# A change to a kernel

A Trainium2 kernel in raw Bass. Each change is traced through the code before it is run; then its result is given, and at the end why.

## The inputs

The reference program's inputs, by name, type and shape:

~~~text
x: float32 [32, 128, 2048]
cond_128: float32 [32, 128]
fside_S_0: float32 [128]
L0_cond_weight: float32 [128, 32, 9]
L0_cond_c_weight: float32 [128, 128]
L1_cond_W0: float32 [128, 128]
L1_cond_b0: float32 [128]
L1_cond_W1: float32 [128, 128]
L1_cond_b1: float32 [128]
L1_cond_W2: float32 [128, 8]
L1_cond_b2: float32 [8]
L1_cond_weight: float32 [8, 128, 128, 1]
L1_cond_bias_k: float32 [8, 128]
L2_cond_weight: float32 [128, 32, 9]
L2_cond_c_weight: float32 [128, 128]
L3_cond_W0: float32 [128, 128]
L3_cond_b0: float32 [128]
L3_cond_W1: float32 [128, 128]
L3_cond_b1: float32 [128]
L3_cond_W2: float32 [128, 8]
L3_cond_b2: float32 [8]
L3_cond_weight: float32 [8, 128, 128, 1]
L3_cond_bias_k: float32 [8, 128]
~~~

## The kernel

This version passes the check below. Lines that stand in the diff are not repeated here, as marked.

~~~python
from contextlib import ExitStack
# ... lines 2 to 10 stand in the diff
G = 4
CG = P // G
K = 9
PH = P // CG
N = L // PH
NE = 8
REACH = 3
# ... lines 18 to 23 stand in the diff
        def sb(name, shape, dt=F32):
            return ctx.enter_context(nc.sbuf_tensor(name, shape, dt))
        def sem(name):
            return ctx.enter_context(nc.semaphore(name))
        cond_t = sb("cond_t", [P, NB])
# ... lines 29 to 34 stand in the diff
        w2 = [sb(f"w2_{l}", [P, NE]) for l in range(2)]
        b0 = [sb(f"b0_{l}", [P, 1]) for l in range(2)]
# ... lines 37 to 42 stand in the diff
        top = [sb(f"top{l}", [NB, 1]) for l in range(2)]
        expo = [sb(f"expo{l}", [NB, NE]) for l in range(2)]
        total = [sb(f"total{l}", [NB, 1]) for l in range(2)]
        att = [sb(f"att{l}", [NB, NE]) for l in range(2)]
        att_diag = [sb(f"att_diag{l}", [NB, NB, NE]) for l in range(2)]
# ... lines 48 to 101 stand in the diff
            def load_x(b, s):
                sp.dma_start(x_in[s][:], t["x"][bass.ds(b, 1), :, :].rearrange("b c l -> (b c) l")
                             ).then_inc(x_loaded[s], 16)
            def move_x(i, s):
# ... lines 106 to 122 stand in the diff
                    for s in range(NS):
                        move_x(i + 1, s)
                for s in range(NS):
                    b = sample(i, s)
# ... lines 127 to 138 stand in the diff
            for s in range(NS):
# ... lines 140 to 155 stand in the diff
                half, n = NE // 2, 1
                while half:
                    pool.wait_ge(pool_step, done + n)
# ... lines 159 to 342 stand in the diff
    by_group = w.reshape(G, CG, CG, K)
    for p in range(PH):
        for q in range(PH):
            for m in range(REACH):
                tap = PH * (m - 1) + p - q + K // 2
                if 0 <= tap < K:
                    t[p, :, :, q, m, :] = by_group[:, :, :, tap].transpose(2, 0, 1)
    return t.reshape(P, G, PH, REACH, CG)
def kernel(**inputs):
    import numpy as np
    import concourse.bacc as bacc
    from concourse.bass_utils import run_bass_kernel_spmd
    a = {k: np.asarray(v) for k, v in inputs.items()}
    lay = {"x": a["x"], "cond_t": a["cond_128"].T, "fside": a["fside_S_0"].reshape(P, 1),
           "eye": np.eye(P, dtype=np.float32)}
# ... lines 358 to 369 stand in the diff
         for k, v in lay.items()}
    out = nc.dram_tensor("out", (NB, P, L), F32, kind="ExternalOutput").ap()
    build(nc, t, out)
    r = run_bass_kernel_spmd(nc, [{f"in_{k}": v for k, v in lay.items()}], core_ids=[0])
    return r.results[0]["out"]
~~~

## The check

Each version is built for the chip and then run in the instruction-level simulator with its race detector on. The run must end, and the outputs must be finite and agree with the reference within bounds. A version can fail by a data race, a semaphore race, a deadlock, NaN or inf, wrong values, a read of memory that it has not written, or a refusal by the build. The simulator fills memory that was never written with NaN and refuses most reads of bytes that still belong to an earlier tile.

## Change 1, to the kernel above

~~~diff
--- before.py
+++ after.py
@@ -2,9 +2,12 @@
 import concourse.bass as bass
 from concourse import mybir
 F32 = mybir.dt.float32
+F16 = mybir.dt.float16
+I32 = mybir.dt.int32
 ALU = mybir.AluOpType
 ACT = mybir.ActivationFunctionType
 AX = mybir.AxisListType
+MAX = bass.bass_isa.ReduceOp.max
 P = 128
 NB = 32
 L = 2048
@@ -18,6 +21,18 @@
 NS = 2
 PAIRS = NB // NS
 MOVES = PH * G
+HI, LO = 0, 1
+PASSES = ((HI, HI), (HI, LO), (LO, HI))
+EXPONENT = 0x7F800000
+VALUE_TOP = 2.0 ** 14
+WEIGHT_TOP = 2.0 ** 13
+TINY = 2.0 ** -60
+S_X, S_MIX0, S_CONV1, S_MIX1, S_OUT, S_MORE = 0, 1, 2, 3, 4, 5
+NSC = S_MORE + G - 1
+B_CONV = (0, 2)
+B_MIX0 = (1, 4, 5, 6)
+B_MIX1 = 3
+NBIAS = NSC - 1
 def build(nc, t, out):
     ctx = ExitStack()
     with ctx:
@@ -29,6 +44,7 @@
         eye = sb("eye_sb", [P, P])
         fside = sb("fside_sb", [P, 1])
         toep = [sb(f"toep{l}", [P, G, PH, REACH, CG]) for l in range(2)]
+        conv_rows = [sb(f"conv_rows{l}", [P, CG * K]) for l in range(2)]
         cw_t = [sb(f"cw_t{l}", [P, P]) for l in range(2)]
         w0 = [sb(f"w0_{l}", [P, P]) for l in range(2)]
         w1 = [sb(f"w1_{l}", [P, P]) for l in range(2)]
@@ -37,6 +53,7 @@
         b1 = [sb(f"b1_{l}", [P, 1]) for l in range(2)]
         b2 = [sb(f"b2_{l}", [NB, NE]) for l in range(2)]
         experts = [sb(f"experts{l}", [P, NE, P]) for l in range(2)]
+        expert_rows = sb("expert_rows", [P, NE, P])
         bias_k = [sb(f"bias_k{l}", [NE, P]) for l in range(2)]
         hid = [sb(f"hid{l}", [P, 2, NB]) for l in range(2)]
         logit = [sb(f"logit{l}", [NB, NE]) for l in range(2)]
@@ -48,54 +65,89 @@
         att_t = [sb(f"att_t{l}", [NE, NB]) for l in range(2)]
         ones = sb("ones", [NB, P])
         att_all = [sb(f"att_all{l}", [P, NB, NE]) for l in range(2)]
-        biases = sb("biases", [P, NB, 3 + G])
-        bias_now = [sb(f"bias_now{s}", [P, 3 + G]) for s in range(NS)]
+        eye_scaled = [sb(f"eye_scaled{l}", [P, P]) for l in range(2)]
+        toep_half = [sb(f"toep_half{l}", [P, 2, G, PH, REACH, CG], F16) for l in range(2)]
+        biases = sb("biases", [P, NB, NBIAS])
+        row_top = sb("row_top", [P, NE])
+        toep_max = sb("toep_max", [P, 2])
+        stats = sb("stats", [P, 9])
+        stats_all = sb("stats_all", [P, 9])
+        weight_scale = sb("weight_scale", [P, 4])
+        weight_undo = sb("weight_undo", [P, 4])
+        grow = sb("grow", [P, NSC])
+        shift = sb("shift", [P, NSC])
         x_in = [sb(f"x_in{s}", [P, L]) for s in range(NS)]
-        x_ph = [sb(f"x_ph{s}", [P, PH, N]) for s in range(NS)]
-        conv_in = [[sb(f"conv_in{l}_{s}", [P, G, N + 2]) for s in range(NS)] for l in range(2)]
-        mix_in = [[sb(f"mix_in{l}_{s}", [P, PH, N]) for s in range(NS)] for l in range(2)]
+        x_max = [sb(f"x_max{s}", [P, 1]) for s in range(NS)]
+        x_seen = [sb(f"x_seen{s}", [P, 1]) for s in range(NS)]
+        x_all = [sb(f"x_all{s}", [P, 1]) for s in range(NS)]
+        bound = [sb(f"bound{s}", [P, NSC]) for s in range(NS)]
+        power = [sb(f"power{s}", [P, NSC]) for s in range(NS)]
+        scale = [sb(f"scale{s}", [P, NSC]) for s in range(NS)]
+        factor = [sb(f"factor{s}", [P, 4]) for s in range(NS)]
+        affine_next = [sb(f"affine_next{s}", [P, 4 + NBIAS]) for s in range(NS)]
+        affine = [sb(f"affine{s}", [P, 4 + NBIAS]) for s in range(NS)]
+        x_ph = [sb(f"x_ph{s}", [P, 2, PH, N], F16) for s in range(NS)]
+        conv_in = [[sb(f"conv_in{l}_{s}", [P, 2, G, N + 2], F16) for s in range(NS)] for l in range(2)]
+        mix_in = [[sb(f"mix_in{l}_{s}", [P, 2, PH, N], F16) for s in range(NS)] for l in range(2)]
+        value = [sb(f"value{s}", [P, 4, N]) for s in range(NS)]
         y_out = [sb(f"y_out{s}", [P, L]) for s in range(NS)]
         prod = [sb(f"prod{l}", [P, NE, P]) for l in range(2)]
-        mat = [[sb(f"mat{l}_{s}", [P, P]) for s in range(NS)] for l in range(2)]
+        mat = [sb(f"mat{l}", [P, P]) for l in range(2)]
+        mat_half = [[sb(f"mat_half{l}_{s}", [P, 2, P], F16) for s in range(NS)] for l in range(2)]
         banks = [ctx.enter_context(nc.psum_tensor(f"bank{i}", [P, N], F32)) for i in range(8)]
-        loads = []
-        loads.append((cond_t, t["cond_t"]))
+        load_toep = [(toep[0], t["toep0"]), (eye, t["eye"])]
+        load_router = [(cond_t, t["cond_t"])]
         for l in range(2):
-            loads += [(w0[l], t[f"w0_{l}"]), (b0[l], t[f"b0_{l}"]), (w1[l], t[f"w1_{l}"]),
-                      (b1[l], t[f"b1_{l}"]), (w2[l], t[f"w2_{l}"]), (b2[l], t[f"b2_{l}"]),
-                      (bias_k[l], t[f"bias_k{l}"]), (cw_t[l], t[f"cw_t{l}"])]
-        loads += [(eye, t["eye"]), (fside, t["fside"])]
-        for l in range(2):
-            loads += [(toep[l], t[f"toep{l}"]), (experts[l], t[f"experts{l}"])]
-        ALL = 16 * len(loads)
-        consts = sem("consts")
+            load_router += [(w0[l], t[f"w0_{l}"]), (b0[l], t[f"b0_{l}"]), (w1[l], t[f"w1_{l}"]),
+                            (b1[l], t[f"b1_{l}"]), (w2[l], t[f"w2_{l}"]), (b2[l], t[f"b2_{l}"]),
+                            (bias_k[l], t[f"bias_k{l}"]), (cw_t[l], t[f"cw_t{l}"])]
+        load_router += [(fside, t["fside"])]
+        load_rest = [(experts[0], t["experts0"]), (toep[1], t["toep1"]), (experts[1], t["experts1"]),
+                     (conv_rows[0], t["conv_rows0"]), (conv_rows[1], t["conv_rows1"]),
+                     (expert_rows, t["expert_rows"])]
+        toep_loaded = sem("toep_loaded")
+        router_loaded = sem("router_loaded")
+        rest_loaded = sem("rest_loaded")
+        TOEP, ROUTER, REST = 16 * len(load_toep), 16 * len(load_router), 16 * len(load_rest)
         x_loaded = [sem(f"x_loaded{s}") for s in range(NS)]
+        x_max_ready = sem("x_max_ready")
+        x_all_ready = sem("x_all_ready")
+        x_scale_ready = sem("x_scale_ready")
+        x_high = sem("x_high")
         x_split = sem("x_split")
         x_moved = [sem(f"x_moved{s}") for s in range(NS)]
-        conv_done = [sem(f"conv_done{l}") for l in range(2)]
-        mix_done = [sem(f"mix_done{l}") for l in range(2)]
-        mix_in_ready = [sem(f"mix_in_ready{l}") for l in range(2)]
-        conv1_in_ready = sem("conv1_in_ready")
+        affine_ready = sem("affine_ready")
+        product = [sem(f"product{k}") for k in range(4)]
+        valued = [sem(f"valued{k}") for k in range(3)]
+        split = [sem(f"split{k}") for k in range(3)]
         y_ready = sem("y_ready")
         y_stored = [sem(f"y_stored{s}") for s in range(NS)]
         mat_ready = [sem(f"mat_ready{l}") for l in range(2)]
         pool_step = sem("pool_step")
         dve_step = sem("dve_step")
-        act_step = sem("act_step")
-        s_z = sem("mlp_product")
-        s_h = sem("hidden_ready")
-        s_att = sem("att_stage")
-        s_pe = sem("setup_product")
-        setup_dve = sem("setup_dve")
-        bias_ready = sem("bias_ready")
+        ones_ready = sem("ones_ready")
+        borders_zero = sem("borders_zero")
+        toep_max_ready = sem("toep_max_ready")
+        toep_max_all = sem("toep_max_all")
+        toep_ready = sem("toep_ready")
+        stats_ready = sem("stats_ready")
+        stats_reduced = sem("stats_reduced")
+        att_all_ready = sem("att_all_ready")
+        router_product = sem("router_product")
+        router_hidden = sem("router_hidden")
+        logit_ready = sem("logit_ready")
+        exp_ready = sem("exp_ready")
+        att_ready = sem("att_ready")
+        att_t_ready = sem("att_t_ready")
+        spread_product = sem("spread_product")
+        conv_bias_product = sem("conv_bias_product")
+        mix_bias_product = sem("mix_bias_product")
         def sample(i, s):
             return i * NS + s
-        def bias(s, col):
-            return bias_now[s][:, col:col + 1]
-        def each_pair(eng, body):
-            with eng.Fori(0, PAIRS - 1) as i:
-                body(i, False)
-            body(PAIRS - 1, True)
+        def repeats(i):
+            return not isinstance(i, int) or i > 0
+        def layer_input(k, s):
+            return conv_in[1][s][:, :, :, 1:N + 1] if k == 1 else mix_in[k // 2][s][:]
         block = ctx.enter_context(nc.Block())
         @block.sync
         def _(sp):
@@ -106,17 +158,17 @@
                 sp.wait_ge(x_split, sample(i, s) + 1)
                 for p in range(PH):
                     for g in range(G):
-                        sp.dma_start(conv_in[0][s][CG * p:CG * (p + 1), g, 1:N + 1],
-                                     x_ph[s][CG * g:CG * (g + 1), p, :]).then_inc(x_moved[s], 16)
+                        sp.dma_start(conv_in[0][s][CG * p:CG * (p + 1), :, g, 1:N + 1],
+                                     x_ph[s][CG * g:CG * (g + 1), :, p, :]).then_inc(x_moved[s], 16)
             for s in range(NS):
                 load_x(s, s)
-            for dst, src in loads:
-                sp.dma_start(dst[:], src).then_inc(consts, 16)
-            sp.wait_ge(setup_dve, 1)
+            for dst, src in load_toep:
+                sp.dma_start(dst[:], src).then_inc(toep_loaded, 16)
+            for dst, src in load_rest:
+                sp.dma_start(dst[:], src).then_inc(rest_loaded, 16)
+            sp.wait_ge(borders_zero, 1)
             for s in range(NS):
                 move_x(0, s)
-            for s in range(NS):
-                sp.wait_ge(x_split, s + 1)
                 load_x(NS + s, s)
             def pair(i, last):
                 if not last:
@@ -127,12 +179,9 @@
                     sp.wait_ge(y_ready, PH * (b + 1))
                     sp.dma_start(out[bass.ds(b, 1), :, :].rearrange("b c l -> (b c) l"), y_out[s][:]
                                  ).then_inc(y_stored[s], 16)
-            def body(i, last):
-                pair(i, last)
             with sp.Fori(0, PAIRS - 2) as i:
                 pair(i, False)
                 for s in range(NS):
-                    sp.wait_ge(x_split, sample(i + 1, s) + 1)
                     load_x(sample(i + 2, s), s)
             pair(PAIRS - 2, False)
             pair(PAIRS - 1, True)
@@ -140,16 +189,16 @@
                 sp.wait_ge(y_stored[s], 16 * PAIRS)
         @block.gpsimd
         def _(pool):
-            nc.gpsimd.memset(ones[:], 1.0).then_inc(pool_step, 1)
-            pool.wait_ge(s_att, 6)
-            pool.wait_ge(consts, ALL)
-            STEPS = 4
-            def mix_matrix(l, i, s, first):
-                b = sample(i, s)
-                done = (b * 2 + l) * STEPS + 1
-                if not first:
-                    pool.wait_ge(mix_done[l], PH * (b - NS + 1))
-                if s or not first:
+            SUMS = 5
+            def all_reduce(i, s):
+                b = sample(i, s)
+                pool.wait_ge(x_max_ready, b + 1)
+                nc.gpsimd.tensor_tensor(x_seen[s][:], x_max[s][:], x_max[s][:], ALU.max)
+                nc.gpsimd.partition_all_reduce(x_all[s][:], x_max[s][:], P, MAX).then_inc(x_all_ready, 1)
+            def mix_matrix(l, i, s):
+                b = sample(i, s)
+                done = (b * 2 + l) * SUMS
+                if s or repeats(i):
                     pool.wait_ge(mat_ready[l], b)
                 weight = att_all[l][:, bass.ds(b, 1), :].rearrange("p b k -> p (b k)").unsqueeze(2).broadcast_to([P, NE, P])
                 nc.gpsimd.tensor_tensor(prod[l][:], experts[l][:], weight, ALU.mult).then_inc(pool_step, 1)
@@ -159,184 +208,342 @@
                     nc.gpsimd.tensor_tensor(prod[l][:, 0:half, :], prod[l][:, 0:half, :],
                                             prod[l][:, half:2 * half, :], ALU.add).then_inc(pool_step, 1)
                     half, n = half // 2, n + 1
+                if repeats(i):
+                    pool.wait_ge(product[2 * l + 1], PH * (b - NS + 1))
                 pool.wait_ge(pool_step, done + n)
-                nc.gpsimd.tensor_tensor(mat[l][s][:], prod[l][:, 0, :], eye[:], ALU.add
+                nc.gpsimd.tensor_tensor(mat_half[l][s][:, HI, :], prod[l][:, 0, :], eye_scaled[l][:], ALU.add)
+                nc.gpsimd.tensor_tensor(mat[l][:], prod[l][:, 0, :], eye_scaled[l][:], ALU.add).then_inc(pool_step, 1)
+                pool.wait_ge(pool_step, done + n + 1)
+                nc.gpsimd.tensor_tensor(mat_half[l][s][:, LO, :], mat[l][:], mat_half[l][s][:, HI, :], ALU.subtract
                                         ).then_inc(mat_ready[l], 1)
-            for s in range(NS):
+            nc.gpsimd.memset(ones[:], 1.0).then_inc(ones_ready, 1)
+            all_reduce(0, 0)
+            pool.wait_ge(toep_max_ready, 1)
+            nc.gpsimd.partition_all_reduce(toep_max[:, 1:2], toep_max[:, 0:1], P, MAX).then_inc(toep_max_all, 1)
+            all_reduce(0, 1)
+            pool.wait_ge(stats_ready, 1)
+            nc.gpsimd.partition_all_reduce(stats_all[:], stats[:], P, MAX).then_inc(stats_reduced, 1)
+            pool.wait_ge(att_all_ready, 1)
+            for l in range(2):
+                for s in range(NS):
+                    mix_matrix(l, 0, s)
+            with pool.Fori(1, PAIRS) as i:
+                for s in range(NS):
+                    all_reduce(i, s)
                 for l in range(2):
-                    mix_matrix(l, 0, s, True)
-            with pool.Fori(1, PAIRS) as i:
-                for s in range(NS):
-                    for l in range(2):
-                        mix_matrix(l, i, s, False)
+                    for s in range(NS):
+                        mix_matrix(l, i, s)
         @block.scalar
         def _(act):
-            def split_x(i, s, earlier):
-                b = sample(i, s)
-                act.wait_ge(x_loaded[s], 16 * (i + 1))
-                if earlier:
+            def high_x(i, s):
+                b = sample(i, s)
+                act.wait_ge(x_scale_ready, b + 1)
+                if repeats(i):
                     act.wait_ge(x_moved[s], 16 * MOVES * i)
-                nc.scalar.activation(x_ph[s][:], x_in[s][:].rearrange("c (n p) -> c p n", p=PH),
-                                     ACT.Copy).then_inc(x_split, 1)
+                nc.scalar.activation(x_ph[s][:, HI, :, :], x_in[s][:].rearrange("c (n p) -> c p n", p=PH),
+                                     ACT.Identity, scale=scale[s][:, S_X:S_X + 1]).then_inc(x_high, 1)
+            def evacuate(k, i, s):
+                b = sample(i, s)
+                for q in range(4):
+                    act.wait_ge(product[k], 4 * b + q + 1)
+                    if k < 3:
+                        dst, done = value[s][:, q, :], valued[k]
+                    else:
+                        dst, done = y_out[s][:].rearrange("c (n p) -> c p n", p=PH)[:, q, :], y_ready
+                    col = 4 + (B_CONV[0], B_MIX0[q], B_CONV[1], B_MIX1)[k]
+                    nc.scalar.activation(dst, banks[4 * s + q][:], ACT.Identity, bias=affine[s][:, col:col + 1],
+                                         scale=affine[s][:, k:k + 1]).then_inc(done, 1)
+            for dst, src in load_router:
+                act.dma_start(dst[:], src).then_inc(router_loaded, 16)
+            act.wait_ge(router_loaded, ROUTER)
+            for l in range(2):
+                act.wait_ge(router_product, l + 1)
+                nc.scalar.activation(hid[l][:, 0, :], banks[4 + l][:, 0:NB], ACT.Gelu, bias=b0[l][:]).then_inc(router_hidden, 1)
+            for l in range(2):
+                act.wait_ge(router_product, l + 3)
+                nc.scalar.activation(hid[l][:, 1, :], banks[4 + l][:, NB:2 * NB], ACT.Gelu, bias=b1[l][:]).then_inc(router_hidden, 1)
             for s in range(NS):
-                split_x(0, s, False)
-            act.wait_ge(consts, ALL)
-            for l in range(2):
-                act.wait_ge(s_z, l + 1)
-                nc.scalar.activation(hid[l][:, 0, :], banks[l][:, 0:NB], ACT.Gelu, bias=b0[l][:]).then_inc(s_h, 1)
-            for l in range(2):
-                act.wait_ge(s_z, l + 3)
-                nc.scalar.activation(hid[l][:, 1, :], banks[l][:, NB:2 * NB], ACT.Gelu, bias=b1[l][:]).then_inc(s_h, 1)
-            for l in range(2):
-                act.wait_ge(s_att, l + 1)
-                nc.scalar.activation(expo[l][:], logit[l][:], ACT.Exp, accum_out=total[l][:]).then_inc(act_step, 1)
+                high_x(0, s)
+            for l in range(2):
+                act.wait_ge(logit_ready, l + 1)
+                nc.scalar.activation(expo[l][:], logit[l][:], ACT.Exp, accum_out=total[l][:]).then_inc(exp_ready, 1)
             def body(i, last):
-                act.wait_ge(bias_ready, sample(i, NS))
-                for l in range(2):
-                    for s in range(NS):
-                        b = sample(i, s)
-                        for q in range(PH):
-                            act.wait_ge(conv_done[l], PH * b + q + 1)
-                            nc.scalar.activation(mix_in[l][s][:, q, :], banks[PH * s + q][:], ACT.Identity,
-                                                 bias=bias(s, 0 if l == 0 else 1 + G)).then_inc(mix_in_ready[l], 1)
-                    if l == 0 and not last:
-                        for s in range(NS):
-                            split_x(i + 1, s, True)
-            act.wait_ge(setup_dve, 2)
-            each_pair(act, body)
+                act.wait_ge(affine_ready, sample(i, NS))
+                for s in range(NS):
+                    evacuate(0, i, s)
+                for s in range(NS):
+                    evacuate(1, i, s)
+                for s in range(NS):
+                    if not last:
+                        high_x(i + 1, s)
+                    evacuate(2, i, s)
+                for s in range(NS):
+                    if repeats(i):
+                        act.wait_ge(y_stored[s], 16 * i)
+                    evacuate(3, i, s)
+            body(0, False)
+            with act.Fori(1, PAIRS - 1) as i:
+                body(i, False)
+            body(PAIRS - 1, True)
         @block.vector
         def _(dve):
-            count = [0]
-            def step(ins):
-                count[0] += 1
+            before, made = [0], [0]
+            PER_TURN = 3 * NS * 4 + NS * 2 + NS * 5
+            def step(ins, i=0):
+                made[0] += 1
                 ins.then_inc(dve_step, 1)
-                dve.wait_ge(dve_step, count[0])
-            for l in range(2):
-                for s in range(NS):
-                    nc.vector.memset(conv_in[l][s][:, :, 0:1], 0.0)
-                    last = nc.vector.memset(conv_in[l][s][:, :, N + 1:N + 2], 0.0)
-            last.then_inc(setup_dve, 1)
-            dve.wait_ge(consts, ALL)
-            for l in range(2):
+                dve.wait_ge(dve_step, before[0] + made[0] + PER_TURN * i)
+            def largest_x(i, s):
+                dve.wait_ge(x_loaded[s], 16 * (i + 1))
+                nc.vector.tensor_reduce(x_max[s][:], x_in[s][:], AX.X, ALU.max, apply_absolute_value=True
+                                        ).then_inc(x_max_ready, 1)
+            def scale_x(i, s, turn):
+                dve.wait_ge(x_all_ready, sample(i, s) + 1)
+                step(nc.vector.tensor_scalar(bound[s][:, S_X:S_X + 1], x_all[s][:], 1 / VALUE_TOP, TINY, ALU.mult, ALU.max), turn)
+                step(nc.vector.tensor_scalar(power[s][:, S_X:S_X + 1].bitcast(I32), bound[s][:, S_X:S_X + 1].bitcast(I32),
+                                             EXPONENT, None, ALU.bitwise_and), turn)
+                nc.vector.reciprocal(scale[s][:, S_X:S_X + 1], power[s][:, S_X:S_X + 1]).then_inc(x_scale_ready, 1)
+            def low_x(i, s):
+                dve.wait_ge(x_high, sample(i, s) + 1)
+                nc.vector.scalar_tensor_tensor(x_ph[s][:, LO, :, :], x_in[s][:].rearrange("c (n p) -> c p n", p=PH),
+                                               scale[s][:, S_X:S_X + 1], x_ph[s][:, HI, :, :], ALU.mult, ALU.subtract
+                                               ).then_inc(x_split, 1)
+            def scale_values(i, s, turn):
+                b = sample(i, s)
+                rest = slice(S_X + 1, NSC)
+                step(nc.vector.scalar_tensor_tensor(bound[s][:, rest], grow[:, rest], bound[s][:, S_X:S_X + 1],
+                                                    shift[:, rest], ALU.mult, ALU.add), turn)
+                step(nc.vector.tensor_scalar(power[s][:, rest].bitcast(I32), bound[s][:, rest].bitcast(I32), EXPONENT,
+                                             None, ALU.bitwise_and), turn)
+                step(nc.vector.reciprocal(scale[s][:, rest], power[s][:, rest]), turn)
+                step(nc.vector.tensor_tensor(factor[s][:], power[s][:, 0:4], weight_undo[:], ALU.mult), turn)
+                nc.vector.tensor_tensor(affine_next[s][:, 0:4], scale[s][:, 1:5], factor[s][:], ALU.mult)
+                step(nc.vector.tensor_tensor(affine_next[s][:, 4:4 + NBIAS], scale[s][:, rest],
+                                             biases[:, bass.ds(b, 1), :].rearrange("p b c -> p (b c)"), ALU.mult), turn)
+            def halve(k, i, s):
+                b = sample(i, s)
+                for q in range(4):
+                    dve.wait_ge(valued[k], 4 * b + q + 1)
+                    step(nc.vector.tensor_copy(layer_input(k, s)[:, HI, q, :], value[s][:, q, :]), i)
+                    nc.vector.tensor_tensor(layer_input(k, s)[:, LO, q, :], value[s][:, q, :],
+                                            layer_input(k, s)[:, HI, q, :], ALU.subtract).then_inc(split[k], 1)
+            def halve_toep(l):
+                high, low = (toep_half[l][:, h].rearrange("p g q m c -> p (g q m c)") for h in (HI, LO))
+                whole = toep[l][:].rearrange("p g q m c -> p (g q m c)")
+                by = weight_scale[:, 2 * l:2 * l + 1]
+                step(nc.vector.tensor_scalar(high, whole, by, None, ALU.mult))
+                nc.vector.scalar_tensor_tensor(low, whole, by, high, ALU.mult, ALU.subtract).then_inc(toep_ready, 1)
+            def add_residual(l):
                 for g in range(G):
                     own = toep[l][:, g, :, 1, :]
-                    step(nc.vector.tensor_tensor(own, own, eye[:].rearrange("p (q i) -> p q i", q=PH), ALU.add))
-            for l in range(2):
-                dve.wait_ge(s_z, l + 5)
-                step(nc.vector.tensor_tensor(logit[l][:], banks[l][0:NB, 128:128 + NE], b2[l][:], ALU.add))
+                    ins = nc.vector.tensor_tensor(own, own, eye[:].rearrange("p (q i) -> p q i", q=PH), ALU.add)
+                step(ins)
+            for l in range(2):
+                for s in range(NS):
+                    nc.vector.memset(conv_in[l][s][:, :, :, 0:1], 0.0)
+                    last = nc.vector.memset(conv_in[l][s][:, :, :, N + 1:N + 2], 0.0)
+            last.then_inc(borders_zero, 1)
+            largest_x(0, 0)
+            dve.wait_ge(toep_loaded, TOEP)
+            add_residual(0)
+            nc.vector.tensor_reduce(toep_max[:, 0:1], toep[0][:].rearrange("p g q m c -> p (g q m c)"), AX.X, ALU.max,
+                                    apply_absolute_value=True).then_inc(toep_max_ready, 1)
+            scale_x(0, 0, 0)
+            dve.wait_ge(toep_max_all, 1)
+            step(nc.vector.tensor_scalar(toep_max[:, 1:2], toep_max[:, 1:2], 1.0, 1 / WEIGHT_TOP, ALU.add, ALU.mult))
+            step(nc.vector.tensor_scalar(weight_undo[:, 0:1].bitcast(I32), toep_max[:, 1:2].bitcast(I32), EXPONENT, None,
+                                         ALU.bitwise_and))
+            step(nc.vector.reciprocal(weight_scale[:, 0:1], weight_undo[:, 0:1]))
+            halve_toep(0)
+            low_x(0, 0)
+            largest_x(0, 1)
+            dve.wait_ge(router_loaded, ROUTER)
+            for l in range(2):
+                dve.wait_ge(router_product, l + 5)
+                step(nc.vector.tensor_tensor(logit[l][:], banks[4 + l][0:NB, 128:128 + NE], b2[l][:], ALU.add))
                 step(nc.vector.tensor_reduce(top[l][:], logit[l][:], AX.X, ALU.max))
-                nc.vector.tensor_scalar(logit[l][:], logit[l][:], top[l][:], None, ALU.subtract).then_inc(s_att, 1)
-            for l in range(2):
-                dve.wait_ge(act_step, l + 1)
+                nc.vector.tensor_scalar(logit[l][:], logit[l][:], top[l][:], None, ALU.subtract).then_inc(logit_ready, 1)
+            scale_x(0, 1, 0)
+            low_x(0, 1)
+            for l in range(2):
+                dve.wait_ge(exp_ready, l + 1)
                 step(nc.vector.reciprocal(total[l][:], total[l][:]))
                 step(nc.vector.tensor_scalar(att[l][:], expo[l][:], total[l][:], None, ALU.mult))
                 nc.vector.tensor_tensor(att_diag[l][:], eye[0:NB, 0:NB].unsqueeze(2).broadcast_to([NB, NB, NE]),
-                                        att[l][:].unsqueeze(1).broadcast_to([NB, NB, NE]), ALU.mult).then_inc(s_att, 1)
-            for l in range(2):
-                dve.wait_ge(s_pe, l + 1)
-                nc.vector.tensor_copy(att_t[l][:], banks[2 + l][0:NE, 0:NB])
-                nc.vector.tensor_copy(att_all[l][:], banks[4 + l][:, 0:NB * NE].rearrange("p (b k) -> p b k", k=NE)
-                                      ).then_inc(s_att, 1)
-            dve.wait_ge(s_pe, 3)
-            for l, col in ((0, 0), (1, 1 + G)):
-                nc.vector.tensor_scalar(biases[:, :, col], banks[6][:, NB * l:NB * (l + 1)], fside[:], None, ALU.add)
-            dve.wait_ge(s_pe, 4)
-            nc.vector.tensor_copy(biases[:, :, 1:1 + G],
-                                  banks[7][:, 0:G * NB].rearrange("p (g b) -> p b g", g=G))
-            nc.vector.tensor_copy(biases[:, :, 2 + G], banks[7][:, G * NB:(G + 1) * NB]).then_inc(setup_dve, 1)
-            dve.wait_ge(setup_dve, 2)
+                                        att[l][:].unsqueeze(1).broadcast_to([NB, NB, NE]), ALU.mult).then_inc(att_ready, 1)
+            dve.wait_ge(rest_loaded, REST)
+            add_residual(1)
+            for col, a in ((0, experts[0][:].rearrange("p k o -> p (k o)")),
+                           (1, toep[1][:].rearrange("p g q m c -> p (g q m c)")),
+                           (2, experts[1][:].rearrange("p k o -> p (k o)"))):
+                nc.vector.tensor_reduce(stats[:, col:col + 1], a, AX.X, ALU.max, apply_absolute_value=True)
+            for col, a in ((3, conv_rows[0]), (5, conv_rows[1])):
+                nc.vector.tensor_reduce(stats[:, col:col + 1], a[:], AX.X, ALU.add, apply_absolute_value=True)
+            step(nc.vector.tensor_reduce(row_top[:], expert_rows[:], AX.X, ALU.add, apply_absolute_value=True))
+            nc.vector.tensor_reduce(stats[:, 4:5], row_top[:], AX.X, ALU.max)
+            dve.wait_ge(conv_bias_product, 1)
+            for l in range(2):
+                nc.vector.tensor_scalar(biases[:, :, B_CONV[l]], banks[6][:, NB * l:NB * (l + 1)], fside[:], None, ALU.add)
+            for l in range(2):
+                dve.wait_ge(spread_product, l + 1)
+                nc.vector.tensor_copy(att_t[l][:], banks[4 + l][0:NE, 160:160 + NB]).then_inc(att_t_ready, 1)
+            dve.wait_ge(mix_bias_product, 1)
+            for h in range(G):
+                nc.vector.tensor_copy(biases[:, :, B_MIX0[h]], banks[7][:, NB * h:NB * (h + 1)])
+            step(nc.vector.tensor_copy(biases[:, :, B_MIX1], banks[7][:, G * NB:(G + 1) * NB]))
+            for col, b in ((6, B_CONV[0]), (8, B_CONV[1])):
+                nc.vector.tensor_reduce(stats[:, col:col + 1], biases[:, :, b], AX.X, ALU.max, apply_absolute_value=True)
+            nc.vector.tensor_reduce(stats[:, 7:8], banks[7][:, 0:G * NB], AX.X, ALU.max, apply_absolute_value=True
+                                    ).then_inc(stats_ready, 1)
+            dve.wait_ge(stats_reduced, 1)
+            step(nc.vector.tensor_scalar(stats_all[:, 0:6], stats_all[:, 0:6], 1.0, None, ALU.add))
+            nc.vector.tensor_scalar(stats_all[:, 6:9], stats_all[:, 6:9], 1 / VALUE_TOP, None, ALU.mult)
+            step(nc.vector.tensor_scalar(stats_all[:, 0:3], stats_all[:, 0:3], 1 / WEIGHT_TOP, None, ALU.mult))
+            step(nc.vector.tensor_scalar(weight_undo[:, 1:4].bitcast(I32), stats_all[:, 0:3].bitcast(I32), EXPONENT, None,
+                                         ALU.bitwise_and))
+            step(nc.vector.reciprocal(weight_scale[:, 1:4], weight_undo[:, 1:4]))
+            for l in range(2):
+                by = weight_scale[:, 2 * l + 1:2 * l + 2]
+                nc.vector.tensor_scalar(eye_scaled[l][:], eye[:], by, None, ALU.mult)
+                last = nc.vector.tensor_scalar(att_all[l][:], banks[4 + l][:, 256:512].rearrange("p (b k) -> p b k", k=NE),
+                                               by, None, ALU.mult)
+            last.then_inc(att_all_ready, 1)
+            row0, row1, row2 = (stats_all[:, c:c + 1] for c in (3, 4, 5))
+            more = slice(S_MORE, NSC)
+            nc.vector.memset(grow[:, S_OUT:S_OUT + 1], 0.0)
+            nc.vector.memset(shift[:, S_OUT:S_OUT + 1], 1.0)
+            nc.vector.tensor_copy(grow[:, S_MIX0:S_MIX0 + 1], row0)
+            nc.vector.tensor_copy(shift[:, S_MIX0:S_MIX0 + 1], stats_all[:, 6:7])
+            nc.vector.tensor_tensor(grow[:, S_CONV1:S_CONV1 + 1], row0, row1, ALU.mult)
+            step(nc.vector.tensor_scalar(shift[:, S_CONV1:S_CONV1 + 1], stats_all[:, 6:7], row1, stats_all[:, 7:8],
+                                         ALU.mult, ALU.add))
+            nc.vector.tensor_tensor(grow[:, S_MIX1:S_MIX1 + 1], grow[:, S_CONV1:S_CONV1 + 1], row2, ALU.mult)
+            nc.vector.tensor_scalar(shift[:, S_MIX1:S_MIX1 + 1], shift[:, S_CONV1:S_CONV1 + 1], row2, stats_all[:, 8:9],
+                                    ALU.mult, ALU.add)
+            for a in (grow, shift):
+                last = nc.vector.tensor_copy(a[:, more], a[:, S_CONV1:S_CONV1 + 1].broadcast_to([P, G - 1]))
+            step(last)
+            for s in range(NS):
+                scale_values(0, s, 0)
+            halve_toep(1)
+            before[0], made[0] = made[0], 0
             def body(i, last):
-                if not isinstance(i, int):
-                    dve.wait_ge(y_ready, PH * sample(i, 0))
-                for s in range(NS):
-                    nc.vector.tensor_copy(bias_now[s][:], biases[:, bass.ds(sample(i, s), 1), :].rearrange(
-                        "p b c -> p (b c)")).then_inc(bias_ready, 1)
-                dve.wait_ge(bias_ready, sample(i, NS))
-                for s in range(NS):
-                    b = sample(i, s)
-                    for h in range(G):
-                        dve.wait_ge(mix_done[0], G * b + h + 1)
-                        nc.vector.tensor_scalar(conv_in[1][s][:, h, 1:N + 1], banks[PH * s + h][:],
-                                                bias(s, 1 + h), None, ALU.add).then_inc(conv1_in_ready, 1)
-                for s in range(NS):
-                    b = sample(i, s)
-                    dve.wait_ge(y_stored[s], 16 * i) if not isinstance(i, int) or i else None
-                    for q in range(PH):
-                        dve.wait_ge(mix_done[1], PH * b + q + 1)
-                        nc.vector.tensor_scalar(y_out[s][:].rearrange("c (n p) -> c p n", p=PH)[:, q, :],
-                                                banks[PH * s + q][:], bias(s, 2 + G), None, ALU.add
-                                                ).then_inc(y_ready, 1)
+                made[0] = 0
+                if repeats(i):
+                    dve.wait_ge(y_ready, 4 * sample(i, 0))
+                for s in range(NS):
+                    nc.vector.tensor_copy(affine[s][:], affine_next[s][:]).then_inc(affine_ready, 1)
+                for s in range(NS):
+                    halve(0, i, s)
+                if not last:
+                    for s in range(NS):
+                        largest_x(i + 1, s)
+                for s in range(NS):
+                    halve(1, i, s)
+                if not last:
+                    for s in range(NS):
+                        scale_x(i + 1, s, i)
+                for s in range(NS):
+                    halve(2, i, s)
+                    if not last:
+                        low_x(i + 1, s)
+                if not last:
+                    for s in range(NS):
+                        scale_values(i + 1, s, i)
+                    assert made[0] == PER_TURN
             body(0, False)
-            with dve.Fori(1, PAIRS) as i:
+            with dve.Fori(1, PAIRS - 1) as i:
                 body(i, False)
+            body(PAIRS - 1, True)
         @block.tensor
         def _(pe):
-            pe.wait_ge(consts, ALL)
-            for l in range(2):
-                nc.tensor.matmul(banks[l][:, 0:NB], w0[l][:], cond_t[:], start=True, stop=True).then_inc(s_z, 1)
-            for l in range(2):
-                pe.wait_ge(s_h, l + 1)
-                nc.tensor.matmul(banks[l][:, NB:2 * NB], w1[l][:], hid[l][:, 0, :], start=True, stop=True).then_inc(s_z, 1)
-            for l in range(2):
-                pe.wait_ge(s_h, l + 3)
-                nc.tensor.matmul(banks[l][0:NB, 128:128 + NE], hid[l][:, 1, :], w2[l][:], start=True, stop=True).then_inc(s_z, 1)
-            pe.wait_ge(pool_step, 1)
-            for l in range(2):
-                pe.wait_ge(s_att, l + 3)
-                nc.tensor.matmul(banks[2 + l][0:NE, 0:NB], att[l][:], eye[0:NB, 0:NB], start=True, stop=True)
-                nc.tensor.matmul(banks[4 + l][:, 0:NB * NE], ones[:], att_diag[l][:].rearrange("p b k -> p (b k)"),
-                                 start=True, stop=True).then_inc(s_pe, 1)
+            def conv_bank(l, s, q):
+                bank = banks[4 * s + q]
+                n = 0
+                for m in range(REACH):
+                    for w, x in PASSES:
+                        for g in range(G):
+                            last = nc.tensor.matmul(bank[CG * g:CG * (g + 1), :], toep_half[l][:, w, g, q, m, :],
+                                                    conv_in[l][s][:, x, g, m:m + N], start=n == 0,
+                                                    stop=n == REACH * len(PASSES) - 1, tile_position=(0, CG * g))
+                        n += 1
+                last.then_inc(product[2 * l], 1)
+            def conv(l, i, s):
+                b = sample(i, s)
+                if l == 0:
+                    pe.wait_ge(x_moved[s], 16 * MOVES * (i + 1))
+                else:
+                    pe.wait_ge(split[1], 4 * (b + 1))
+                for q in range(PH):
+                    if l == 0 and repeats(i):
+                        pe.wait_ge(y_ready, 4 * (b - NS) + q + 1)
+                    conv_bank(l, s, q)
+            def mix(l, i, s):
+                b = sample(i, s)
+                pe.wait_ge(mat_ready[l], b + 1)
+                pe.wait_ge(split[2 * l], 4 * (b + 1))
+                for h in range(G):
+                    bank = banks[4 * s + h]
+                    for n, (w, x) in enumerate(PASSES):
+                        flags = dict(start=n == 0, stop=n == len(PASSES) - 1)
+                        if l == 0:
+                            for p in range(PH):
+                                last = nc.tensor.matmul(bank[CG * p:CG * (p + 1), :],
+                                                        mat_half[0][s][:, w, CG * h:CG * (h + 1)],
+                                                        mix_in[0][s][:, x, p, :], tile_position=(0, CG * p), **flags)
+                        else:
+                            last = nc.tensor.matmul(bank[:], mat_half[1][s][:, w, :], mix_in[1][s][:, x, h, :], **flags)
+                    last.then_inc(product[2 * l + 1], 1)
+            pe.wait_ge(router_loaded, ROUTER)
+            for l in range(2):
+                nc.tensor.matmul(banks[4 + l][:, 0:NB], w0[l][:], cond_t[:], start=True, stop=True).then_inc(router_product, 1)
             for l in range(2):
                 last = nc.tensor.matmul(banks[6][:, NB * l:NB * (l + 1)], cw_t[l][:], cond_t[:], start=True, stop=True)
-            last.then_inc(s_pe, 1)
-            pe.wait_ge(s_att, 6)
+            last.then_inc(conv_bias_product, 1)
+            for l in range(2):
+                pe.wait_ge(router_hidden, l + 1)
+                nc.tensor.matmul(banks[4 + l][:, NB:2 * NB], w1[l][:], hid[l][:, 0, :], start=True, stop=True
+                                 ).then_inc(router_product, 1)
+            for l in range(2):
+                pe.wait_ge(router_hidden, l + 3)
+                nc.tensor.matmul(banks[4 + l][0:NB, 128:128 + NE], hid[l][:, 1, :], w2[l][:], start=True, stop=True
+                                 ).then_inc(router_product, 1)
+            pe.wait_ge(borders_zero, 1)
+            pe.wait_ge(toep_ready, 1)
+            pe.wait_ge(x_moved[0], 16 * MOVES)
+            conv_bank(0, 0, 0)
+            pe.wait_ge(toep_loaded, TOEP)
+            pe.wait_ge(ones_ready, 1)
+            for l in range(2):
+                pe.wait_ge(att_ready, l + 1)
+                nc.tensor.matmul(banks[4 + l][0:NE, 160:160 + NB], att[l][:], eye[0:NB, 0:NB], start=True, stop=True)
+                nc.tensor.matmul(banks[4 + l][:, 256:512], ones[:], att_diag[l][:].rearrange("p b k -> p (b k)"),
+                                 start=True, stop=True).then_inc(spread_product, 1)
+            conv_bank(0, 0, 1)
+            conv_bank(0, 0, 2)
+            pe.wait_ge(att_t_ready, 2)
             for h in range(G):
                 for p in range(PH):
                     nc.tensor.matmul(banks[7][CG * p:CG * (p + 1), NB * h:NB * (h + 1)],
                                      bias_k[0][:, CG * h:CG * (h + 1)], att_t[0][:], start=True, stop=True,
                                      tile_position=(0, CG * p))
             nc.tensor.matmul(banks[7][:, G * NB:(G + 1) * NB], bias_k[1][:], att_t[1][:], start=True, stop=True
-                             ).then_inc(s_pe, 1)
-            pe.wait_ge(setup_dve, 2)
-            def conv(l, i, s, earlier):
-                b = sample(i, s)
-                if l == 0:
-                    pe.wait_ge(x_moved[s], 16 * MOVES * (i + 1))
-                else:
-                    pe.wait_ge(conv1_in_ready, G * (b + 1))
-                for q in range(PH):
-                    bank = banks[PH * s + q]
-                    if l == 0 and earlier:
-                        pe.wait_ge(y_ready, PH * (b - NS) + q + 1)
-                    for m in range(REACH):
-                        for g in range(G):
-                            last = nc.tensor.matmul(bank[CG * g:CG * (g + 1), :], toep[l][:, g, q, m, :],
-                                                    conv_in[l][s][:, g, m:m + N], start=m == 0, stop=m == REACH - 1,
-                                                    tile_position=(0, CG * g))
-                    last.then_inc(conv_done[l], 1)
-            def mix(l, i, s):
-                b = sample(i, s)
-                pe.wait_ge(mat_ready[l], b + 1)
-                pe.wait_ge(mix_in_ready[l], PH * (b + 1))
-                for h in range(G):
-                    bank = banks[PH * s + h]
-                    if l == 0:
-                        for p in range(PH):
-                            last = nc.tensor.matmul(bank[CG * p:CG * (p + 1), :], mat[0][s][:, CG * h:CG * (h + 1)],
-                                                    mix_in[0][s][:, p, :], start=True, stop=True,
-                                                    tile_position=(0, CG * p))
-                    else:
-                        last = nc.tensor.matmul(bank[:], mat[1][s][:], mix_in[1][s][:, h, :], start=True, stop=True)
-                    last.then_inc(mix_done[l], 1)
-            def body(i, earlier):
+                             ).then_inc(mix_bias_product, 1)
+            conv_bank(0, 0, 3)
+            pe.wait_ge(att_all_ready, 1)
+            conv(0, 0, 1)
+            def body(i, first):
                 for l in range(2):
-                    for s in range(NS):
-                        conv(l, i, s, earlier)
+                    if l or not first:
+                        if l:
+                            pe.wait_ge(toep_ready, 2)
+                        for s in range(NS):
+                            conv(l, i, s)
                     for s in range(NS):
                         mix(l, i, s)
-            body(0, False)
+            body(0, True)
             with pe.Fori(1, PAIRS) as i:
-                body(i, True)
+                body(i, False)
 def toeplitz(w):
     import numpy as np
     t = np.zeros((PH, CG, G, PH, REACH, CG), w.dtype)
@@ -358,12 +565,14 @@
     for l in range(2):
         conv, mix = f"L{2 * l}_cond_", f"L{2 * l + 1}_cond_"
         lay[f"toep{l}"] = toeplitz(a[conv + "weight"])
+        lay[f"conv_rows{l}"] = a[conv + "weight"].reshape(P, CG * K)
         lay[f"cw_t{l}"] = a[conv + "c_weight"].T
         lay[f"w0_{l}"], lay[f"w1_{l}"], lay[f"w2_{l}"] = a[mix + "W0"], a[mix + "W1"], a[mix + "W2"]
         lay[f"b0_{l}"], lay[f"b1_{l}"] = a[mix + "b0"].reshape(P, 1), a[mix + "b1"].reshape(P, 1)
         lay[f"b2_{l}"] = np.broadcast_to(a[mix + "b2"], (NB, NE))
         lay[f"experts{l}"] = a[mix + "weight"][..., 0].transpose(2, 0, 1)
         lay[f"bias_k{l}"] = a[mix + "bias_k"]
+    lay["expert_rows"] = a["L1_cond_weight"][..., 0].transpose(1, 0, 2)
     lay = {k: np.ascontiguousarray(v) for k, v in lay.items()}
     nc = bacc.Bacc("TRN2", target_bir_lowering=False, num_devices=1)
     t = {k: nc.dram_tensor(f"in_{k}", v.shape, mybir.dt.from_np(v.dtype), kind="ExternalInput").ap()
~~~

### Trace

Step 1. Hunks in order.
- Constants: F16, I32, MAX, `HI`/`LO`, `PASSES`, scale columns `S_*`, bias columns, `NBIAS` = 7, `NSC` = 8.
- Buffers: new `conv_rows`, `expert_rows`, scale and statistic tiles, `value`. `x_ph`, `conv_in`, `mix_in` and the mixing matrices become fp16 pairs; `mat` is now one fp32 tile per layer.
- Semaphores: loads split into `toep_loaded`, `router_loaded`, `rest_loaded`; new `x_max_ready`, `x_all_ready`, `x_scale_ready`, `product`, `valued`, `split` and others. `ones` moves from `pool_step` to `ones_ready`.
- sync: moves carry both halves; the next x load follows `move_x`, which waits on `x_split`.
- gpsimd: `all_reduce`, `SUMS = 5`, the `done` base, a high/low matrix, loops reordered.
- scalar: router loads, `high_x`, `evacuate`.
- vector: scales, splits, residuals, statistics, `PER_TURN`.
- tensor: three passes per product, setup interleaved with `conv_bank`.
- host: `conv_rows`, `expert_rows`.

Step 2. Space. Large tiles in bytes per partition: `toep` 12288, `toep_half` 12288, `conv_rows` 2304, `experts` 8192, `expert_rows` 4096, six weight matrices 3072, `eye` and `eye_scaled` 1536, `att_diag` and `att_all` 4096, `x_in` 16384, `x_ph` 16384, `conv_in` 32896, `mix_in` 32768, `value` 16384, `y_out` 16384, `prod` 8192, `mat` and `mat_half` 3072, `biases` 896. The sum is 191232, with a few KiB of small tiles. The Trainium skill's SBUF page gives about 208 KiB, which is 212992 bytes, so more than 5 KiB remains.

Step 3. Setup on sync. Can `load_x(NS + s, s)` overwrite `x_in[s]` too early? `move_x(0, s)` holds `sp.wait_ge(x_split, sample(i, s) + 1)`, and `x_split` comes from `low_x`, after `x_high` (the scalar read) and after `largest_x` on the same vector queue. All three readers are finished by then. The borders are covered by `sp.wait_ge(borders_zero, 1)`.

Step 4. Does setup get as far as the mixing matrices, or does it stall? Vector runs `largest_x(0, 0)`; Pool answers with `all_reduce(0, 0)`; vector adds the residual and sets `toep_max_ready`; Pool reduces, then waits for `x_max_ready` 2. Scalar needs `router_product` 1 to 4, which tensor gives after `router_loaded` without needing Pool. Then `high_x(0, 0)` runs, and `low_x(0, 0)` sets `x_split` to 1. Vector does `largest_x(0, 1)`, the logits (`router_product` 5 and 6), `scale_x(0, 1)` and `low_x(0, 1)`. Scalar's `high_x(0, 1)` has `x_scale_ready` 2 before `low_x(0, 1)` needs it. Exponentials, `att_ready`, `spread_product`, `att_t_ready`, `mix_bias_product`, `stats_ready`, `stats_reduced` and `att_all_ready` then follow in a chain. Tensor's `conv_bank(0, 0, 0)` needs `toep_ready` 1 and `x_moved[0]`, both available. No cycle appears here, so Pool passes `pool.wait_ge(att_all_ready, 1)`.

Step 5. PSUM banks in setup. Convolutions use banks 0 to 3, while router products use 4 to 7. Does tensor write bank 4 at columns 160 to 191 while vector reads logits at 128 to 135? `pe.wait_ge(att_ready, l + 1)` follows vector's logit add through the exponential. Scalar's reads of banks 4 and 5 precede `router_hidden` 1 to 4, which gate the next writes. Bank 7 is last read by the reduce that sets `stats_ready`, and bank 4 by the copy that sets `att_all_ready`; `conv(0, 0, 1)` sits behind that semaphore. These accesses are ordered.

Step 6. `mix_matrix` increments of `pool_step`. The multiply gives 1. The loop `half, n = NE // 2, 1` runs for half = 4, 2, 1, giving three more, so n ends at 4. The HI add has no increment, and the `mat` add gives a fifth. That is 5 per call, equal to `SUMS`. The memset of `ones` now increments `ones_ready`, so the old `+ 1` in `done` rightly goes. No other printed line increments `pool_step`.

Step 7. Does the base agree with the call order? The line is `done = (b * 2 + l) * SUMS`, which numbers calls as (b0,l0), (b0,l1), (b1,l0), (b1,l1): the layer changes fastest. The former loops were `for s` outside `for l`, which matched. The new text is

`for l in range(2):`
`    for s in range(NS):`
`        mix_matrix(l, 0, s)`

so the real order is (b0,l0), (b1,l0), (b0,l1), (b1,l1).

First call, b = 0, l = 0: done = 0. Waits for 1, 2, 3, 4 and 5 are each met; the count ends at 5 and `mat_ready[0]` becomes 1.

Second call, s = 1, b = 1, l = 0: done = (1*2 + 0)*5 = 10. `pool.wait_ge(mat_ready[l], b)` needs 1 and is met. The multiply raises the count to 6. The first pass of the loop then executes `pool.wait_ge(pool_step, done + n)` with 10 + 1 = 11. The count is 6, and only later Pool instructions, queued behind this wait, could raise it.

Step 8. Could anything release it? `pool_step` is incremented only by `mix_matrix`, on this same queue. The wait of 11 against 6 is a fixed number, independent of timing, so Pool stops for ever.

Step 9. Effect on the rest. Vector's `scale_x(1, 0, 0)` waits for `x_all_ready` 3, which `all_reduce(1, 0)` would give after the stuck call. Tensor's `mix(0, 0, 1)` needs `mat_ready[0]` 2 and has 1. Scalar then waits for `product[1]` 5, and sync for `y_ready`. All engines stop in pair 0.

Step 10. Remaining places before that point. `PER_TURN` = 24 + 4 + 10 = 38: `halve` gives 3*2*4 = 24, `scale_x` 2 per sample, `scale_values` 5 per sample, so the vector count agrees. `mat[l]` is rewritten for s = 1 only after `mat_ready[0]` 1, which follows the LO subtract. `x_max` is rewritten after `x_all_ready`. `PASSES` keep `start=n == 0` on the first product in each 32-partition column group, a quadrant of its own, so no flag clears another group's sum. Operands on Pool lie in SBUF only. The Trainium skill does not say more on `partition_all_reduce`; nothing printed refuses it.

Step 11. Weighing. A refusal by the build or a race would have to rest on something not seen in the printed lines, and the orderings traced before the stop close. The mismatch between `(b * 2 + l) * SUMS` and the layer-outer loop is certain on every schedule, at the second `mix_matrix` call. The forecast is that the run will never end: Pool waits for 11 on a semaphore stuck at 6.

Verdict before the run: it deadlocks (chance of passing: 2 in 100).

### Result

The version was refused by the build.

~~~text
AssertionError: tensor_tensor on nc.gpsimd: max with in0 dt.float32, in1 dt.float32 and out dt.float32 has no Pool-engine datapath: with a floating-point out the Pool engine runs only pow, or add, subtract and mult on floating-point inputs (neuron-cc: NCC_IBIR766 "the Pool engine only supports pow/add/subtract/mult for float TensorTensor", or NCC_IXCG966 / NCC_IXCG083 when in0 is a 32- or 64-bit integer); use nc.vector.tensor_tensor
  line 581, in kernel: build(nc, t, out)
  line 190, in build: @block.gpsimd
  line 220, in _: all_reduce(0, 0)
  line 196, in all_reduce: nc.gpsimd.tensor_tensor(x_seen[s][:], x_max[s][:], x_max[s][:], ALU.max)
~~~

## Trying a fix

The message refuses the first line of work in `all_reduce`: `x_seen[s]` takes `ALU.max` of `x_max[s]` with itself on `nc.gpsimd`, all dt.float32. With a floating-point output a `tensor_tensor` on that engine runs only pow, or add, subtract and mult on floating-point inputs, as the message puts it. The change added this line; `all_reduce(0, 0)` reaches it first. `x_seen` has no printed reader, so a repair needs only a permitted operation that still reads `x_max[s]`; `ALU.add` supplies it. The other Pool `tensor_tensor` lines use mult, add or subtract. Step 7 holds as a second fault: `(b * 2 + l) * SUMS` asks for 11 at the second call, where the count is 6. The base must number pair, then layer, then sample. Correcting it keeps the new loop order.

~~~diff
--- before.py
+++ after.py
@@ -194,9 +194,9 @@
                 b = sample(i, s)
                 pool.wait_ge(x_max_ready, b + 1)
-                nc.gpsimd.tensor_tensor(x_seen[s][:], x_max[s][:], x_max[s][:], ALU.max)
+                nc.gpsimd.tensor_tensor(x_seen[s][:], x_max[s][:], x_max[s][:], ALU.add)
                 nc.gpsimd.partition_all_reduce(x_all[s][:], x_max[s][:], P, MAX).then_inc(x_all_ready, 1)
             def mix_matrix(l, i, s):
                 b = sample(i, s)
-                done = (b * 2 + l) * SUMS
+                done = (i * 2 * NS + l * NS + s) * SUMS
                 if s or repeats(i):
                     pool.wait_ge(mat_ready[l], b)
~~~

The addition is on the permitted list, and its result feeds nothing printed. The new base gives 0, 5, 10, 15 in pair 0 and starts pair 1 at 20, which matches five increments per call in the printed order. No buffer or semaphore is added. The remaining risk is a further refusal, such as in `partition_all_reduce` or the bit masks, or a race that the build error hid; the traced orderings close, so a pass is likely. Chance of passing: 79 in 100.

The patched version passed the check.

The run confirms that both lines together pass the check; the patched version was not run on a chip. The patch cures the refusal for the check, with no order added and the new loop order kept. It gives up only the value in `x_seen`, now twice `x_max`, which nothing printed reads. The `done` line was not tested alone, so the deadlock rests on the count. Swapping the loops back would mend it too.

## Why change 1 failed

The deciding rule comes from the build's message: a `tensor_tensor` on Pool is allowed by its ALU operation and its input and output dtypes together. Both tiles come from `sb(...)` without a dtype, so they are `F32`. Before the change, the printed Pool `tensor_tensor` lines used only `ALU.mult` and `ALU.add`. The maximum over partitions is a separate instruction, `partition_all_reduce`, which the build accepts.

The second fault has its own rule: a base for a counted wait must number the calls in the order in which the queue runs them. The former loops, sample outside layer, kept that order.

On a chip. The build refuses this version, so no program exists and nothing reaches a chip.

The trace in hindsight. Step 10 has the gap: "Operands on Pool lie in SBUF only" and, of `partition_all_reduce`, "nothing printed refuses it" check the memory space and the neighbouring instruction. They never hold `ALU.max` and the dtype of the `tensor_tensor` against what Pool can run. Step 4 also passed "Pool answers with `all_reduce(0, 0)`" without opening its body. The sign was printed: `ALU.max` is the only Pool `tensor_tensor` operation in the version other than mult, add and subtract.

Step 11 set a build refusal aside as resting on something not seen in the printed lines; the line is printed.

Steps 6 to 8 recount correctly, but a run-time stop ranks behind a refusal, and no run showed it. Step 5 slips on bank 4: the operation that sets `att_all_ready` reads bank 5, and the last read of bank 4 is the `l = 0` operation of the same loop, earlier on the same queue. Step 9 errs on sync: `pair(0, False)` reaches `move_x(1, 0)`, whose `x_split` wait of 3 comes before the `y_ready` wait. It errs on vector too: `halve(1, 0, 1)` waits for `valued[1]` 5, which scalar cannot give without `product[1]` 5, so vector stops there and never reaches `scale_x(1, 0, 0)`. The patched version changes both the operation and the base of the count, and passes.

To carry over. When a change adds a `tensor_tensor` on `nc.gpsimd`, check its ALU operation against the input and output dtypes: by this message a floating-point output allows only pow, or add, subtract and mult on floating-point inputs. Rank a build refusal before any run-time stop.
